# A change to a kernel

A Trainium2 kernel in raw Bass for eight cores. Each change is traced through the code before it is run; then its result is given, and at the end why.

## The inputs

From the reference program:

~~~python
kernel_name = 'mk_seq_postln_d1_jaxref_1024_dd55cb'
def setup_inputs(seed: int = 0):
    np.random.seed(seed)
    _w = jnp.asarray
    def _L0_attn_setup():
        import jax, jax.numpy as jnp
        import numpy as np
        B, S, HID = (2, 2048, 1024)
        NH, NKV, D = (16, 4, 64)
        SCALE = 1.0 / np.sqrt(D).astype(np.float32)
        SOFTCAP = 30.0
        WINDOW = 1024
        NEG = -1e+30
        key = jax.random.key(seed)
        kx, kq, kk, kv, ko = jax.random.split(key, 5)
        std = 0.02
        return {'x': jax.random.normal(kx, (B, S, HID), jnp.float32), 'Wq': jax.random.normal(kq, (NH * D, HID), jnp.float32) * std, 'Wk': jax.random.normal(kk, (NKV * D, HID), jnp.float32) * std, 'Wv': jax.random.normal(kv, (NKV * D, HID), jnp.float32) * std, 'Wo': jax.random.normal(ko, (HID, NH * D), jnp.float32) * std}
    _L0_attn_in = _L0_attn_setup()
    def _L0_ffn_setup():
        import jax, jax.numpy as jnp
        import numpy as np
        EPS = 1e-05
        def _quantize(W):
            gamma = jnp.mean(jnp.abs(W))
            return jnp.clip(jnp.round(W / (gamma + EPS)), -1.0, 1.0)
        key = jax.random.key(seed)
        k_x, k_w1, k_b1, k_w2, k_b2 = jax.random.split(key, 5)
        n_embd = 1024
        d_ff = 4 * n_embd
        B, S = (4, 4096)
        bound1 = 1.0 / np.sqrt(n_embd)
        bound2 = 1.0 / np.sqrt(d_ff)
        x = jax.random.normal(k_x, (B, S, n_embd), dtype=jnp.float32)
        W1 = jax.random.uniform(k_w1, (d_ff, n_embd), jnp.float32, -bound1, bound1)
        b1 = jax.random.uniform(k_b1, (d_ff,), jnp.float32, -bound1, bound1)
        W2 = jax.random.uniform(k_w2, (n_embd, d_ff), jnp.float32, -bound2, bound2)
        b2 = jax.random.uniform(k_b2, (n_embd,), jnp.float32, -bound2, bound2)
        return {'x': x, 'W1': W1, 'b1': b1, 'W2': W2, 'b2': b2}
    _L0_ffn_in = _L0_ffn_setup()
    _d = {
        "L0_attn_x": _L0_attn_in["x"],
        "L0_attn_Wq": _L0_attn_in["Wq"],
        "L0_attn_Wk": _L0_attn_in["Wk"],
        "L0_attn_Wv": _L0_attn_in["Wv"],
        "L0_attn_Wo": _L0_attn_in["Wo"],
        "L0_ffn_W1": _L0_ffn_in["W1"],
        "L0_ffn_b1": _L0_ffn_in["b1"],
        "L0_ffn_W2": _L0_ffn_in["W2"],
        "L0_ffn_b2": _L0_ffn_in["b2"],
    }
    _x0 = _d["L0_attn_x"]
    _d["L0_attn_x"] = jax.random.normal(jax.random.fold_in(jax.random.key(seed), 1), (4, 4096, 1024), dtype=_x0.dtype)
    del _x0
    return _d
~~~

## The kernel

This version passes the check below. Parts that the changes do not touch are left out, as marked.

~~~python
import numpy as np
import ml_dtypes
from contextlib import ExitStack
import concourse.bass as bass
import concourse.mybir as mybir
from concourse.bass_utils import run_bass_kernel_spmd
F32 = mybir.dt.float32
BF16 = mybir.dt.bfloat16
FP8 = mybir.dt.float8e4
AF = mybir.ActivationFunctionType
ALU = mybir.AluOpType
AX = mybir.AxisListType
NEG = -1.0e30
ROUND = 12582912.0
B, S, DM = 4, 4096, 1024
NH, NKV, HD = 16, 4, 64
WINDOW = 1024
QTOK = 2048
CTX = 3072
DCH = DM // 128
NCB = CTX // 512
NBLK = QTOK // 512
NREL = 9
CTXCH = CTX // 128
DFF = 4096
NFC = DFF // 128
EPS = 1e-5
QCNT = float(DM * DFF)
NUNIT = 32
NTILE = NUNIT * NREL
NCHUNK = NTILE // 3
NSLOT = 130
NRING = 6
NPASS = 64
NQO = 2
def spread(slots, first, per, items):
    for n, item in enumerate(items):
        slots[first + int(n / per)].append(item)
def f1_items(k):
    return [("f1", k, fc) for fc in range(NFC)]
def f2_items(k, lo, hi):
    return [("f2", k, dc * 4 + q) for dc in range(lo, hi) for q in range(4)]
def wo_items(k):
    return [("wo", k, hc) for hc in range(DCH)]
def k_item(cb, p):
    return ("k", cb, p)
def v_items(cb):
    return [("v", cb, 0), ("v", cb, 1)]
def q_items(cb, half):
    return [("q", cb, half * 4 + j) for j in range(4)]
def unit(u):
    blk, rest = divmod(u, 8)
    p, j = divmod(rest, 4)
    return blk, p, blk * 4 + j
PROLOGUE = (q_items(2, 0) + [("k", 0, 0), ("s", 0, 0), ("s", 1, 0)] + v_items(0)
            + [("s", 2, 0), ("s", 3, 0), ("k", 1, 0), ("s", 4, 0)])
SQRT_OF = {("st1", 0): 0, ("st1", 1): 1, ("st2", 0): 2, ("st1", 2): 3, ("st2", 1): 4,
           ("st1", 3): 5, ("st2", 2): 6, ("st2", 3): 7}
COST = {"gamma": 1.25, "cast1": 0.5, "center": 0.8, "rstd1": 3.4, "norm1": 0.8, "scale1": 0.8, "clip": 0.8}
ROOM = (2.6, 3.8, 1.3)
EARLY = ("norm1",)
def plan():
    fill = [[] for _ in range(NSLOT)]
    spread(fill, 0, 2, [k_item(2, 0)] + v_items(1) + v_items(2))
    spread(fill, 3, 1.63,
           [k_item(0, 1), k_item(1, 1), k_item(2, 1)] + q_items(2, 1)
           + [k_item(3, 0)] + v_items(3) + q_items(3, 0) + [k_item(3, 1)]
# ... lines 68 to 75 left out
    for dc in range(1, 4):
        first += wo_items(1)[3 * dc - 3:3 * dc] + f2_items(0, dc, dc + 1)
    first += f2_items(0, 4, 5) + [("st1", 1, 0), ("st1", 1, 1)] + f2_items(0, 5, 8)
    spread(fill, 51, 2.25, first)
    spread(fill, 70, 3.3,
           f1_items(1)[:6] + [("st2", 0, 0), ("st2", 0, 1)] + f1_items(1)[6:]
           + f2_items(1, 0, 1) + wo_items(2) + f2_items(1, 1, 4)
           + [("st1", 2, 0), ("st1", 2, 1)] + f2_items(1, 4, 8))
    late = (f1_items(2)[:6] + [("st2", 1, 0), ("st2", 1, 1)] + f1_items(2)[6:]
            + f2_items(2, 0, 1) + wo_items(3) + f2_items(2, 1, 4)
            + [("st1", 3, 0), ("st1", 3, 1)] + f2_items(2, 4, 8)
            + f1_items(3)[:6] + [("st2", 2, 0), ("st2", 2, 1)] + f1_items(3)[6:]
            + f2_items(3, 0, 8) + [("st2", 3, 0), ("st2", 3, 1)])
    spread(fill, 93, 4, late)
    where = {item: c for c in range(NSLOT) for item in fill[c]}
    aux = [[] for _ in range(NSLOT)]
    used = [0.0] * NSLOT
    def pack(first, tasks, over=0.0):
        c = first
        for task in tasks:
            while used[c] + COST[task[0]] > ROOM[c % 3] + over and c < NSLOT - 1:
                c += 1
            aux[c].append(task)
            used[c] += COST[task[0]]
    sqrt_at, square_at = {}, {}
    for k in range(NBLK):
# ... lines 102 to 105 left out
        if k == 0:
            pack(c, [("center", k, dc) for dc in range(DCH)], 4.0)
        sqrt_at[c + 1] = SQRT_OF[("st1", k)]
        pack(c + 1, [("rstd1", k, 0)], 4.0)
        pack(c + 2, [("norm1", k, dc) for dc in range(DCH)], 2.2)
        assert all(("norm1", k, dc) not in aux[n] for dc in range(DCH)
                   for n in range(where[("f1", k, 0)], NSLOT))
        if k == 0:
            pack(where[("f1", k, 0)], [("scale1", k, dc) for dc in range(DCH)])
        c = where[("st2", k, 1)] + (1 if k < 3 else 0)
        sqrt_at[c] = SQRT_OF[("st2", k)]
        aux[c + (1 if k < 3 else 0)].append(("rstd2", k, 0))
    pack(2, [("gamma", i, 0) for i in range(32)])
    aux[19].append(("thr", 0, 0))
    for n, i in enumerate(range(32, NPASS)):
        pack(20 + n * 4 // 5, [("gamma", i, 0)], 1.3)
    assert all(("gamma", 31, 0) not in aux[c] for c in range(19, NSLOT))
    assert all(("gamma", 63, 0) not in aux[c] for c in range(46, NSLOT))
    aux[46].append(("thr", 1, 0))
    for n, i in enumerate(range(32, NPASS)):
        pack(47 + n // 2, [("clip", i, 0)], 0.5)
    return fill, aux, sqrt_at, square_at
FILL, AUX, SQRT_AT, SQUARE_AT = plan()
WHERE = {item: c for c in range(NSLOT) for item in FILL[c]}
AUX_AT = {task: c for c in range(NSLOT) for task in AUX[c]}
def group_table():
    groups, scalar_n, vector_n = {}, 0, 0
    order = [(item, "v") for item in PROLOGUE if item[0] != "s"]
    for c in range(NSLOT):
        for pos, item in enumerate(FILL[c]):
            few = len(FILL[c]) < 3
            order.append((item, "s" if item[0] == "f1" and pos in (0, 2) and not few else "v"))
    n = 0
    for item, who in order:
        if item[0] == "f2" and item[2] % 4:
            groups[item] = groups[(item[0], item[1], item[2] // 4 * 4)]
            continue
        if who == "s":
            scalar_n += 1
            groups[item] = (n, "s", scalar_n)
        else:
            vector_n += 1
            groups[item] = (n, "v", vector_n)
        n += 1
    return groups
GROUP = group_table()
BY_INDEX = {v[0]: v for v in GROUP.values()}
def tile_table():
    tiles, last = {}, []
    for c in range(NSLOT):
        for kind, k, j in FILL[c]:
            if kind == "wo":
                key = ("wo", k, j)
            elif kind == "f1":
                key = ("f1", k, j // 2)
            elif kind == "f2":
                key = ("f2", k, j // 2)
            else:
                continue
            if key not in tiles:
                tiles[key] = len(last)
                last.append(0)
            last[tiles[key]] = GROUP[(kind, k, j)][0]
    return tiles, last
TILES, TILE_LAST = tile_table()
QUANT_AT = ([20 + n * 5 // 6 for n in range(32)] + [47 + n * 3 // 5 for n in range(32)])
def sync_order():
    at = {GROUP[item][0]: c for item, c in WHERE.items()}
    free = max(WHERE[("k", 5, 1)], WHERE[("q", 5, 3)]) + 1
    loads = []
    for i in range(NPASS):
        loads.append((AUX_AT[("gamma", i - 4, 0)] if i >= 4 else -1, "gamma", i, 0))
        loads.append((QUANT_AT[max(i - 3, 0)], "quant", i, 0))
    for (kind, k, t), m in TILES.items():
        key = at[TILE_LAST[m - NRING]] if m >= NRING else free
        if k == 0 and kind != "wo":
            key = max(key, QUANT_AT[(0 if kind == "f1" else 32) + 2 * t + 1] + 1)
        loads.append((key, kind, k, t))
    loads.append((AUX_AT[("gamma", NPASS - 1, 0)] + 1, "x", 1, 0))
    loads.append((WHERE[("wo", 2, 0)] - 2, "x", 2, 0))
    loads.append((WHERE[("wo", 3, 0)] - 2, "x", 3, 0))
    return sorted(loads, key=lambda load: load[0])
SEMS = ("consts", "xf0", "xf1", "xcast", "lds", "vrl", "bl", "gwk", "gwv", "gwq0", "gwq1", "xb0", "xb1", "xb2", "xb3", "wos",
        "qin0", "qin1", "qin2", "qin3", "q1red", "gpart", "thr", "vch",
        "qld0", "qld1", "qld2", "q2cmp", "qout0", "qout1", "xc", "xn", "xc2", "sq1", "qclip",
        "score", "tanh", "expd", "pv", "normd", "g", "ga", "gd",
        "w0", "w1", "w2", "w3", "w4", "w5", "xl0", "xl1",
        "cast1", "cast2", "var", "sqd", "rs1", "rs2", "x2b", "gch", "ln2o", "ln2v", "ost0", "ost1", "ost3")
def build_nc():
    nc = bass.Bass("TRN2", target_bir_lowering=False)
    xP = nc.dram_tensor("xP", [NCB, 128, DCH * 512], F32, kind="ExternalInput").ap()
    wqP = nc.dram_tensor("wqP", [2, 128, DCH * 512], F32, kind="ExternalInput").ap()
    wkP = nc.dram_tensor("wkP", [128, DCH * 256], F32, kind="ExternalInput").ap()
    wvP = nc.dram_tensor("wvP", [128, DCH * 256], F32, kind="ExternalInput").ap()
    woP = nc.dram_tensor("woP", [DCH, 128, DCH * 128], F32, kind="ExternalInput").ap()
    w1P = nc.dram_tensor("w1P", [32, 128, 1024], F32, kind="ExternalInput").ap()
    w2P = nc.dram_tensor("w2P", [32, 128, 1024], F32, kind="ExternalInput").ap()
    b1c = nc.dram_tensor("b1c", [128, NFC], F32, kind="ExternalInput").ap()
    b2c = nc.dram_tensor("b2c", [128, DCH], F32, kind="ExternalInput").ap()
    trimask = nc.dram_tensor("trimask", [128, 1024], BF16, kind="ExternalInput").ap()
    identin = nc.dram_tensor("identin", [128, 128], BF16, kind="ExternalInput").ap()
    validrep = nc.dram_tensor("validrep", [128, CTXCH * 64], BF16, kind="ExternalInput").ap()
    outP = nc.dram_tensor("outP", [NBLK, 128, DCH * 512], F32, kind="ExternalOutput").ap()
    wob = nc.dram_tensor("wob", [DCH, 128, DCH * 128], BF16).ap()
    w1q = nc.dram_tensor("w1q", [16, 128, 2048], FP8).ap()
    w2q = nc.dram_tensor("w2q", [16, 128, 2048], FP8).ap()
    es = ExitStack()
    with es:
        sem = {name: es.enter_context(nc.semaphore(name)) for name in SEMS}
        sb = lambda name, shape, dt: es.enter_context(nc.sbuf_tensor(name, shape, dt))
        ps = lambda name, shape: es.enter_context(nc.psum_tensor(name, shape, F32))
# ... lines 217 to 220 left out
        ones_bf = sb("ones_bf", [128, 128], BF16)
# ... lines 222 to 229 left out
        KT = sb("KT", [128, 2 * CTX], BF16)
        Vv = sb("Vv", [128, CTXCH * 256], BF16)
        vrep = sb("vrep", [128, CTXCH * 64], BF16)
        QT = sb("QT", [128, NBLK * DCH * 512], BF16)
        QT_r = QT[:].rearrange("p (b c q) -> p b c q", b=NBLK, c=DCH)
# ... lines 235 to 239 left out
        rstd1 = sb("rstd1", [128, 512], F32)
        mean2 = sb("mean2", [128, 512], F32)
        rstd2 = sb("rstd2", [128, 512], F32)
        var_sb = sb("var_sb", [128, 512], F32)
# ... lines 244 to 246 left out
        with ExitStack() as early:
            sbe = lambda name, shape, dt: early.enter_context(nc.sbuf_tensor(name, shape, dt))
# ... lines 249 to 263 left out
        sq2 = sb("sq2", [128, DCH * 512], BF16)
        x2 = [x2a, x2b_t]
        ring8 = [r[:].bitcast(FP8) for r in ring]
        spsP = [ps(f"spsP{i}", [128, 1024]) for i in range(2)]
        pvO = ps("pvO", [128, 512])
        pvD = ps("pvD", [128, 512])
        gps = [ps(f"gps{i}", [128, 512]) for i in range(2)]
        xbuf_of = {2: (0, 0), 0: (1, 16), 1: (2, 16), 3: (3, 16), 4: (1, 32), 5: (2, 32)}
        def g_done(item):
            return GROUP[item][0] + 1
        def weight(tile, fc_or_dc):
            return ring8[TILES[tile] % NRING][:, fc_or_dc * 128:(fc_or_dc + 1) * 128]
        def p_sync(sync):
            def load_tile(kind, k, t):
                m = TILES[(kind, k, t)]
                if m >= NRING:
                    sync.wait_ge(sem["g"], TILE_LAST[m - NRING] + 1)
                else:
                    sync.wait_ge(sem["g"], max(g_done(("k", 5, 1)), g_done(("q", 5, 3))))
                if kind == "wo" and k == 0:
                    sync.wait_ge(sem["wos"], 16 * DCH)
                if kind == "wo":
                    dst, src = ring[m % NRING][:, :], wob[t]
                else:
                    item = t if kind == "f1" else 16 + t
                    if k == 0:
                        for n in (2 * item, 2 * item + 1):
                            sync.wait_ge(sem[f"qout{n % NQO}"], 16 * (n // NQO + 1))
                    dst, src = ring8[m % NRING][:, :], (w1q if kind == "f1" else w2q)[t]
                sync.dma_start(dst, src).then_inc(sem[f"w{m % NRING}"], 16)
            def x_load(k):
                if k >= 2:
                    sync.wait_ge(sem[f"ost{k % 2}"], 16 * (k // 2))
                if k == 1:
                    sync.wait_ge(sem["q1red"], NPASS)
                sync.dma_start(x2[k % 2][:, :], xP[k + 2]).then_inc(sem[f"xl{k % 2}"], 16)
            def gamma_load(i):
                if i >= 4:
                    sync.wait_ge(sem["q1red"], i - 3)
                src = w1P[i] if i < 32 else w2P[i - 32]
                sync.dma_start(qin[i % 4][:, :], src).then_inc(sem[f"qin{i % 4}"], 16)
            def quant_load(i):
                if i == 0:
                    sync.wait_ge(sem["q1red"], 30)
                if i >= 3:
                    sync.wait_ge(sem["q2cmp"], i - 2)
                src = w1P[i] if i < 32 else w2P[i - 32]
                sync.dma_start(qld[i % 3][:, :], src).then_inc(sem[f"qld{i % 3}"], 16)
            for h in range(2):
                c = slice(h * 2048, (h + 1) * 2048)
                sync.dma_start(x2a[:, c], xP[2][:, c]).then_inc(sem[f"xf{h}"], 16)
            sync.dma_start(id_sb[:, :], identin).then_inc(sem["lds"], 16)
            sync.dma_start(tri_sb[:, :], trimask).then_inc(sem["lds"], 16)
            sync.dma_start(b1_sb[:, :], b1c).then_inc(sem["bl"], 16)
            sync.dma_start(b2_sb[:, :], b2c).then_inc(sem["bl"], 16)
            sync.wait_ge(sem["gwk"], 16)
            sync.dma_start(vrep[:, :], validrep).then_inc(sem["vrl"], 16)
            sync.wait_ge(sem["xb2"], 16)
            for _, kind, a, b in sync_order():
                if kind == "gamma":
                    gamma_load(a)
                elif kind == "quant":
                    quant_load(a)
                elif kind == "x":
                    x_load(a)
                else:
                    load_tile(kind, a, b)
            for dc in range(DCH):
                sync.wait_ge(sem["ln2v"], dc + 1)
                sync.dma_start(outP[3][:, dc * 512:(dc + 1) * 512],
                               x2[1][:, dc * 512:(dc + 1) * 512]).then_inc(sem["ost3"], 16)
            sync.wait_ge(sem["ost0"], 16 * 2)
            sync.wait_ge(sem["ost1"], 16)
            sync.wait_ge(sem["ost3"], 16 * DCH)
        def p_gpsimd(gpsimd):
            ch = [0]
            def chain(ins):
                ins.then_inc(sem["gch"], 1)
                ch[0] += 1
                gpsimd.wait_ge(sem["gch"], ch[0])
            def xb_load(cb):
                buf, count = xbuf_of[cb]
                if cb == 4:
                    gpsimd.wait_ge(sem["g"], g_done(("k", 0, 1)))
                    gpsimd.wait_ge(sem["q1red"], 6)
                elif cb == 5:
                    gpsimd.wait_ge(sem["g"], g_done(("k", 1, 1)))
                    gpsimd.wait_ge(sem["q1red"], 14)
                gpsimd.dma_start(xb[buf][:, :], xP[cb]).then_inc(sem[f"xb{buf}"], 16)
# ... lines 353 to 382 left out
            def ln1_center(k):
                gpsimd.wait_ge(sem["gd"], GROUP[("st1", k, 0)][2])
                xk = x2[k % 2]
                for dc in range(DCH):
                    c = slice(dc * 512, (dc + 1) * 512)
                    gpsimd.tensor_tensor(xk[:, c], xk[:, c], mean1[:, :], ALU.subtract
                                         ).then_inc(sem["xc"], 1)
            def ln1_scale(k):
                xk = x2[k % 2]
                for dc in range(DCH):
                    c = slice(dc * 512, (dc + 1) * 512)
                    gpsimd.wait_ge(sem["x2b"], DCH * k + dc + 1)
                    gpsimd.tensor_tensor(xk[:, c], xk[:, c], rstd1[:, :], ALU.mult
                                         ).then_inc(sem["xn"], 1)
            def ln2_out(k):
                gpsimd.wait_ge(sem["rs2"], k + 1)
                xk = x2[k % 2]
                for dc in range(DCH):
                    c = slice(dc * 512, (dc + 1) * 512)
                    chain(gpsimd.tensor_tensor(xk[:, c], xk[:, c], mean2[:, :], ALU.subtract))
                    gpsimd.tensor_tensor(xk[:, c], xk[:, c], rstd2[:, :], ALU.mult
                                         ).then_inc(sem["ln2o"], 1)
                gpsimd.wait_ge(sem["ln2o"], (k + 1) * DCH)
                gpsimd.dma_start(outP[k], xk[:, :]).then_inc(sem[f"ost{k % 2}"], 16)
            def ln2_center(k):
                gpsimd.wait_ge(sem["gd"], GROUP[("st2", k, 0)][2])
                xk = x2[k % 2]
                for dc in range(DCH):
                    c = slice(dc * 512, (dc + 1) * 512)
                    gpsimd.tensor_tensor(xk[:, c], xk[:, c], mean2[:, :], ALU.subtract
                                         ).then_inc(sem["xc2"], 1)
            for i in range(NPASS):
                quantize(i)
            ln1_center(1)
            ln1_scale(1)
            ln2_out(0)
            ln1_center(2)
            ln1_scale(2)
            ln2_out(1)
            ln1_center(3)
            ln1_scale(3)
            ln2_out(2)
            ln2_center(3)
        def p_tensor(tensor):
            def bank(item):
                n = GROUP[item][0]
                if n >= 2:
                    _, who, count = BY_INDEX[n - 2]
                    tensor.wait_ge(sem["ga" if who == "s" else "gd"], count)
                return gps[n % 2]
            def evacuated(item):
                _, who, count = GROUP[item]
                tensor.wait_ge(sem["ga" if who == "s" else "gd"], count)
            def have_x(cb):
                buf, count = xbuf_of[cb]
                if cb != 2:
                    tensor.wait_ge(sem[f"xb{buf}"], count)
                return xb[buf]
            def tile_in(tile):
                m = TILES[tile]
                tensor.wait_ge(sem[f"w{m % NRING}"], 16 * (m // NRING + 1))
            def proj_k(cb, p):
                x = have_x(cb)
                tensor.wait_ge(sem["gwk"], 16)
                out = bank(("k", cb, p))
                for dc in range(DCH):
                    mm = tensor.matmul(out[:, :], wk_bf[:, dc * 256 + p * 128: dc * 256 + p * 128 + 128],
                                       x[:, dc * 512:(dc + 1) * 512],
                                       start=(dc == 0), stop=(dc == DCH - 1))
                mm.then_inc(sem["g"], 1)
            def proj_v(cb, h):
                x = have_x(cb)
                tensor.wait_ge(sem["gwv"], 16)
                out = bank(("v", cb, h))
                for t in range(2):
                    tc = 2 * h + t
                    for dc in range(DCH):
                        mm = tensor.matmul(out[:, t * 256:(t + 1) * 256],
                                           x[:, dc * 512 + tc * 128: dc * 512 + tc * 128 + 128],
                                           wv_bf[:, dc * 256:(dc + 1) * 256],
                                           start=(dc == 0), stop=(dc == DCH - 1))
                mm.then_inc(sem["g"], 1)
            def proj_q(cb, ch):
                x = have_x(cb)
                tensor.wait_ge(sem[f"gwq{ch // 4}"], 16)
                out = bank(("q", cb, ch))
                for dc in range(DCH):
                    if cb == 2 and ch == 0:
                        tensor.wait_ge(sem["xcast"], dc + 1)
                    c0 = dc * 512 + (ch % 4) * 128
                    mm = tensor.matmul(out[:, :], wq_h[ch // 4][:, c0:c0 + 128],
                                       x[:, dc * 512:(dc + 1) * 512],
                                       start=(dc == 0), stop=(dc == DCH - 1))
                mm.then_inc(sem["g"], 1)
            def wo(k, hc):
                tile_in(("wo", k, hc))
                if hc == 0:
                    tensor.wait_ge(sem["normd"], 8 * (k + 1))
                w = ring[TILES[("wo", k, hc)] % NRING]
                out = bank(("wo", k, hc))
                for jc in range(DCH):
                    mm = tensor.matmul(out[:, :], w[:, jc * 128:(jc + 1) * 128], QT_r[:, k, jc, :],
                                       start=(jc == 0), stop=(jc == DCH - 1))
                mm.then_inc(sem["g"], 1)
            def gamma_sums(w):
                tensor.wait_ge(sem["gpart"], w + 1)
                out = bank(("gam", w, 0))
                tensor.matmul(out[:, 0:16], ones_f32[:, :], gpart[:, w * 16:(w + 1) * 16],
                              start=True, stop=True).then_inc(sem["g"], 1)
            def stats(kind, k, which):
                if kind == "st1":
                    s = sem["cast1" if which == 0 else "sq1"]
                else:
                    s = sem["cast2"]
                sq = sq1 if kind == "st1" else sq2
                out = bank((kind, k, which))
                for dc in range(DCH):
                    tensor.wait_ge(s, DCH * k + dc + 1)
                    rhs = QT_r[:, k, dc, :] if which == 0 else sq[:, dc * 512:(dc + 1) * 512]
                    mm = tensor.matmul(out[:, :], ones_bf[:, :], rhs,
                                       start=(dc == 0), stop=(dc == DCH - 1))
                mm.then_inc(sem["g"], 1)
            def ffn1(k, fc):
                tile = ("f1", k, fc // 2)
                tile_in(tile)
                out = bank(("f1", k, fc))
                for dc in range(DCH):
                    if fc == 0:
                        tensor.wait_ge(sem["x2b"], DCH * k + dc + 1)
                    mm = tensor.matmul(out[:, :], weight(tile, (fc % 2) * 8 + dc), QT_r[:, k, dc, :],
                                       start=(dc == 0), stop=(dc == DCH - 1))
                mm.then_inc(sem["g"], 1)
            def ffn2(k, j):
                dc, q = divmod(j, 4)
# ... lines 517 to 520 left out
                    evacuated(("f1", k, NFC - 2))
                out = bank(("f2", k, dc * 4)) if q == 0 else gps[GROUP[("f2", k, j)][0] % 2]
                for i in range(8):
                    fc = q * 8 + i
                    mm = tensor.matmul(out[:, :], weight(tile, fc % 16),
                                       hT[:, fc * 512:(fc + 1) * 512],
                                       start=(fc == 0), stop=(fc == NFC - 1))
                if q == 3:
                    mm.then_inc(sem["g"], 1)
            def item(it):
                kind, k, j = it
                if kind == "k":
                    proj_k(k, j)
                elif kind == "v":
                    proj_v(k, j)
                elif kind == "q":
                    proj_q(k, j)
                elif kind == "wo":
                    wo(k, j)
                elif kind == "gam":
                    gamma_sums(k)
                elif kind == "f1":
                    ffn1(k, j)
                elif kind == "f2":
                    ffn2(k, j)
                else:
                    stats(kind, k, j)
            def scores(T):
# ... lines 549 to 567 left out
                if edge:
                    moff = 0 if t == 0 else 512
                    for par in range(2):
                        mm = tensor.matmul(out[:, par * 512:(par + 1) * 512], id_sb[:, :],
                                           tri_sb[:, moff:moff + 512], start=False, stop=True)
                mm.then_inc(sem["score"], 1)
            def pv(c):
                u, third = divmod(c, 3)
# ... lines 576 to 578 left out
                    tensor.wait_ge(sem["normd"], u)
                P = Pst[c % 2]
# ... lines 581 to 623 left out
        def p_scalar(scalar):
            def relu(it):
                _, k, fc = it
                n = GROUP[it][0]
                scalar.wait_ge(sem["bl"], 16 * 2)
                scalar.wait_ge(sem["g"], n + 1)
                scalar.activation(hT[:, fc * 512:(fc + 1) * 512], gps[n % 2][:, :], AF.Relu,
                                  bias=b1_sb[:, fc:fc + 1], scale=1.0).then_inc(sem["ga"], 1)
            def squares(k):
                for dc in range(DCH):
                    scalar.wait_ge(sem["cast1"], DCH * k + dc + 1)
                    scalar.activation(sq1[:, dc * 512:(dc + 1) * 512], QT_r[:, k, dc, :], AF.Square
                                      ).then_inc(sem["sq1"], 1)
            def sigma(n):
                scalar.wait_ge(sem["var"], n + 1)
                scalar.activation(sig_sb[:, :], var_sb[:, :], AF.Sqrt).then_inc(sem["sqd"], 1)
            def tanh(T):
                scalar.wait_ge(sem["score"], T + 1)
                if T % 3 == 0 and T >= 3:
                    scalar.wait_ge(sem["expd"], T // 3)
                scalar.activation(Tst[:, (T % 3) * 1024:(T % 3 + 1) * 1024], spsP[T % 2][:, :],
                                  AF.Tanh, scale=1.0 / 240.0).then_inc(sem["tanh"], 1)
            scalar.wait_ge(sem["consts"], 1)
            for c in range(NSLOT):
                if c < NCHUNK:
                    for T in range(3 * c, 3 * c + 3):
                        tanh(T)
                if c >= 1 and len(FILL[c - 1]) > 2 and GROUP[FILL[c - 1][2]][1] == "s":
                    relu(FILL[c - 1][2])
                if c < NCHUNK:
                    scalar.wait_ge(sem["tanh"], 3 * c + 3)
                    if c >= 2:
                        scalar.wait_ge(sem["pv"], c - 1)
                    scalar.activation(Pst[c % 2][:, :], Tst[:, :], AF.Exp, bias=cm30[:, :],
                                      scale=30.0).then_inc(sem["expd"], 1)
                if FILL[c] and GROUP[FILL[c][0]][1] == "s":
                    relu(FILL[c][0])
                if c in SQUARE_AT:
                    squares(SQUARE_AT[c])
                if c in SQRT_AT:
                    sigma(SQRT_AT[c])
        def p_vector(vector):
            ch = [0]
            def chain(ins):
                ins.then_inc(sem["vch"], 1)
                ch[0] += 1
                vector.wait_ge(sem["vch"], ch[0])
            cq = [0]
            def normalize(u):
                blk, p, qt = unit(u)
                q0 = (qt % 4) * 128
                vector.wait_ge(sem["pv"], 3 * (u + 1))
                vector.reciprocal(den_sb[:, 0:256], pvD[:, 0:256])
                chain(vector.reciprocal(den_sb[:, 256:512], pvD[:, 256:512]))
                vector.tensor_tensor(
                    QT_r[:, qt // 4, p * 4:(p + 1) * 4, q0:q0 + 128],
                    pvO[:].rearrange("p (c q) -> p c q", c=4),
                    den_sb[:].rearrange("p (c q) -> p c q", c=4), ALU.mult
                ).then_inc(sem["normd"], 1)
            def gamma_reduce(i):
                vector.wait_ge(sem[f"qin{i % 4}"], 16 * (i // 4 + 1))
                vector.tensor_reduce(
                    qred[:, (i % 32) * 8:(i % 32) * 8 + 8], qin[i % 4][:].rearrange("p (a x) -> p a x", a=8),
                    AX.X, ALU.add, apply_absolute_value=True).then_inc(sem["q1red"], 1)
            def gamma_parts(w):
                vector.wait_ge(sem["q1red"], 32 * (w + 1))
                vector.tensor_reduce(
                    gpart[:, w * 16:(w + 1) * 16],
                    qred[:, :].rearrange("p (a x) -> p a x", a=16),
                    AX.X, ALU.add).then_inc(sem["gpart"], 1)
            def thresholds(w):
                chain(vector.tensor_scalar(lim[:, w:w + 1], gsum[:, w:w + 1], 1.0 / QCNT, EPS,
                                           ALU.mult, ALU.add))
                vector.tensor_single_scalar(nlim[:, w:w + 1], lim[:, w:w + 1], -1.0, ALU.mult)
                vector.reciprocal(inv[:, w:w + 1], lim[:, w:w + 1]).then_inc(sem["thr"], 1)
            def cast1(k, dc):
                xk = x2[k % 2]
                c = slice(dc * 512, (dc + 1) * 512)
                if dc == 0:
                    vector.wait_ge(sem["gd"], GROUP[("wo", k, DCH - 1)][2])
                vector.tensor_copy(QT_r[:, k, dc, :], xk[:, c]).then_inc(sem["cast1"], 1)
            def clip(i):
                vector.wait_ge(sem[f"qld{i % 3}"], 16 * (i // 3 + 1))
                vector.tensor_scalar(qld[i % 3][:, :], qld[i % 3][:, :], lim[:, 1:2], nlim[:, 1:2],
                                     ALU.min, ALU.max).then_inc(sem["qclip"], 1)
            def center(k, dc):
                c = slice(dc * 512, (dc + 1) * 512)
                vector.tensor_tensor(x2[k % 2][:, c], x2[k % 2][:, c], mean1[:, :], ALU.subtract
                                     ).then_inc(sem["xc"], 1)
            def scale1(k, dc):
                c = slice(dc * 512, (dc + 1) * 512)
                vector.tensor_tensor(x2[k % 2][:, c], x2[k % 2][:, c], rstd1[:, :], ALU.mult
                                     ).then_inc(sem["xn"], 1)
            def cast2(k, dc):
                xk = x2[k % 2]
                c = slice(dc * 512, (dc + 1) * 512)
                vector.wait_ge(sem["gd"], GROUP[("f2", k, dc * 4)][2])
                chain(vector.tensor_copy(QT_r[:, k, dc, :], xk[:, c]))
                vector.tensor_tensor(sq2[:, c], QT_r[:, k, dc, :], QT_r[:, k, dc, :], ALU.mult
                                     ).then_inc(sem["cast2"], 1)
            def rstd_1(k):
                vector.wait_ge(sem["sqd"], SQRT_OF[("st1", k)] + 1)
                if k >= 1:
                    vector.wait_ge(sem["xn"], DCH * k)
                vector.reciprocal(rstd1[:, :], sig_sb[:, :]).then_inc(sem["rs1"], 1)
            def norm1(k, dc):
                xk = x2[k % 2]
                c = slice(dc * 512, (dc + 1) * 512)
                if dc == 0:
                    vector.wait_ge(sem["rs1"], k + 1)
                vector.wait_ge(sem["xc"], DCH * k + dc + 1)
                vector.tensor_tensor(QT_r[:, k, dc, :], xk[:, c], rstd1[:, :], ALU.mult
                                     ).then_inc(sem["x2b"], 1)
            def rstd_2(k):
                vector.wait_ge(sem["sqd"], SQRT_OF[("st2", k)] + 1)
                vector.reciprocal(rstd2[:, :], sig_sb[:, :]).then_inc(sem["rs2"], 1)
                if k < 3:
                    return
                vector.wait_ge(sem["rs2"], k + 1)
                xk = x2[k % 2]
                for dc in range(DCH):
                    c = slice(dc * 512, (dc + 1) * 512)
                    vector.wait_ge(sem["xc2"], dc + 1)
                    vector.tensor_tensor(xk[:, c], xk[:, c], rstd2[:, :], ALU.mult
                                         ).then_inc(sem["ln2v"], 1)
            def evacuate(it):
                kind, k, j = it
                n = GROUP[it][0]
                src = gps[n % 2]
                if kind == "f2" and j % 4 != 3:
                    return
                vector.wait_ge(sem["g"], n + 1)
                if kind == "k":
                    vector.tensor_copy(KT[:, j * CTX + k * 512: j * CTX + k * 512 + 512], src[:, :]
                                       ).then_inc(sem["gd"], 1)
                elif kind == "v":
                    vector.tensor_copy(Vv[:, (k * 4 + 2 * j) * 256: (k * 4 + 2 * j) * 256 + 512],
                                       src[:, :]).then_inc(sem["gd"], 1)
                elif kind == "q":
                    vector.tensor_copy(QT_r[:, k - 2, j, :], src[:, :]).then_inc(sem["gd"], 1)
                elif kind == "wo":
                    if j == 0 and k >= 1:
                        vector.wait_ge(sem[f"xl{k % 2}"], 16 * ((k + 1) // 2))
                    xs = x2[k % 2][:, j * 512:(j + 1) * 512]
                    vector.tensor_tensor(xs, src[:, :], xs, ALU.add).then_inc(sem["gd"], 1)
                elif kind == "gam":
                    vector.tensor_reduce(
                        gsum[:, k:k + 1], src[:, 0:16], AX.X, ALU.add).then_inc(sem["gd"], 1)
                    vector.wait_ge(sem["gd"], GROUP[it][2])
                elif kind == "f1":
                    vector.wait_ge(sem["bl"], 16 * 2)
                    vector.tensor_scalar(hT[:, j * 512:(j + 1) * 512], src[:, :],
                                         b1_sb[:, j:j + 1], 0.0, ALU.add, ALU.max
                                         ).then_inc(sem["gd"], 1)
                elif kind == "f2":
                    dc = j // 4
                    xs = x2[k % 2][:, dc * 512:(dc + 1) * 512]
                    vector.wait_ge(sem["xn"], DCH * k + dc + 1)
                    vector.scalar_tensor_tensor(xs, src[:, :], b2_sb[:, dc:dc + 1], xs,
                                                ALU.add, ALU.add).then_inc(sem["gd"], 1)
                    cast2(k, dc)
                else:
                    mean = mean1 if kind == "st1" else mean2
                    if j == 0:
                        if kind == "st2" and k >= 1:
                            vector.wait_ge(sem["ln2o"], DCH * k)
                        vector.tensor_single_scalar(mean[:, :], src[:, :], 1.0 / DM, ALU.mult
                                                    ).then_inc(sem["gd"], 1)
                        vector.wait_ge(sem["gd"], GROUP[it][2])
                    else:
                        m = SQRT_OF[(kind, k)]
                        if m >= 1:
                            vector.wait_ge(sem["rs1"], sum(1 for key, o in SQRT_OF.items()
                                                           if o < m and key[0] == "st1"))
                            vector.wait_ge(sem["rs2"], sum(1 for key, o in SQRT_OF.items()
                                                           if o < m and key[0] == "st2"))
                        chain(vector.tensor_tensor(var_sb[:, :], mean[:, :], mean[:, :], ALU.mult))
                        vector.scalar_tensor_tensor(var_sb[:, :], src[:, :], 1.0 / DM, var_sb[:, :],
                                                    ALU.mult, ALU.subtract).then_inc(sem["gd"], 1)
                        vector.wait_ge(sem["gd"], GROUP[it][2])
                        vector.tensor_scalar(var_sb[:, :], var_sb[:, :], 0.0, EPS, ALU.max, ALU.add
                                             ).then_inc(sem["var"], 1)
            def side_work(task):
                kind, k, j = task
                if kind == "gamma":
                    gamma_reduce(k)
                elif kind == "thr":
                    thresholds(k)
                elif kind == "rstd1":
                    rstd_1(k)
                elif kind == "cast1":
                    cast1(k, j)
                elif kind == "norm1":
                    norm1(k, j)
                elif kind == "center":
                    center(k, j)
                elif kind == "scale1":
                    scale1(k, j)
                elif kind == "clip":
                    clip(k)
                else:
                    rstd_2(k)
# ... lines 826 to 834 left out
                    evacuate(it)
            for c in range(NSLOT):
                for w in range(2):
                    if ("gam", w, 0) in FILL[c]:
                        gamma_parts(w)
                for task in AUX[c]:
                    if task[0] in EARLY:
                        side_work(task)
                for it in FILL[c][:2]:
                    if GROUP[it][1] == "v":
                        evacuate(it)
                first = 1 if c % 3 == 2 and AUX[c] and AUX[c][0][0] == "gamma" else 0
                for task in AUX[c][:first]:
                    side_work(task)
                if c % 3 == 2 and c < NCHUNK:
                    normalize(c // 3)
                for it in FILL[c][2:]:
                    if GROUP[it][1] == "v":
                        evacuate(it)
                for task in AUX[c][first:]:
                    if task[0] not in EARLY:
                        side_work(task)
        with nc.Block() as blk:
            blk.sync(p_sync)
            blk.gpsimd(p_gpsimd)
            blk.tensor(p_tensor)
            blk.vector(p_vector)
            blk.scalar(p_scalar)
    return nc
_NC = None
def _get_nc():
    global _NC
    if _NC is None:
        _NC = build_nc()
    return _NC
def _rows(a, lead):
    return a.reshape(lead, 128, -1).transpose(1, 0, 2)
def _host_inputs(inputs):
# ... lines 873 to 901 left out
    trim = np.ascontiguousarray(
        np.concatenate([np.tile(m0, (1, 4)), np.tile(m8, (1, 4))],
# ... lines 904 to 927 left out
def kernel(**inputs):
    nc = _get_nc()
    in_maps = _host_inputs(inputs)
    res = run_bass_kernel_spmd(nc, in_maps, core_ids=list(range(8)))
    out = np.empty((B, S, DM), dtype=np.float32)
    for c in range(8):
        b, h = c // 2, c % 2
        o = res.results[c]["outP"].reshape(NBLK, 128, DCH, 512)
        out[b, h * QTOK:(h + 1) * QTOK, :] = o.transpose(0, 3, 2, 1).reshape(QTOK, DM)
    return out
~~~

## The check

Each version is built for the chip and then run in the instruction-level simulator with its race detector on. The run must end, and the outputs must be finite and agree with the reference within bounds. A version can fail by a data race, a semaphore race, a deadlock, NaN or inf, wrong values, a read of memory that it has not written, or a refusal by the build. The simulator fills memory that was never written with NaN and refuses most reads of bytes that still belong to an earlier tile.

## Change 1, to the kernel above

~~~diff
--- before.py
+++ after.py
@@ -29,10 +29,11 @@
 NUNIT = 32
 NTILE = NUNIT * NREL
 NCHUNK = NTILE // 3
-NSLOT = 130
+NSLOT = 133
 NRING = 6
 NPASS = 64
 NQO = 2
+POOL_LAST = 5
 def spread(slots, first, per, items):
     for n, item in enumerate(items):
         slots[first + int(n / per)].append(item)
@@ -55,7 +56,7 @@
 PROLOGUE = (q_items(2, 0) + [("k", 0, 0), ("s", 0, 0), ("s", 1, 0)] + v_items(0)
             + [("s", 2, 0), ("s", 3, 0), ("k", 1, 0), ("s", 4, 0)])
 SQRT_OF = {("st1", 0): 0, ("st1", 1): 1, ("st2", 0): 2, ("st1", 2): 3, ("st2", 1): 4,
-           ("st1", 3): 5, ("st2", 2): 6, ("st2", 3): 7}
+           ("st1", 3): 5, ("st2", 2): 6}
 COST = {"gamma": 1.25, "cast1": 0.5, "center": 0.8, "rstd1": 3.4, "norm1": 0.8, "scale1": 0.8, "clip": 0.8}
 ROOM = (2.6, 3.8, 1.3)
 EARLY = ("norm1",)
@@ -85,7 +86,10 @@
             + f2_items(2, 0, 1) + wo_items(3) + f2_items(2, 1, 4)
             + [("st1", 3, 0), ("st1", 3, 1)] + f2_items(2, 4, 8)
             + f1_items(3)[:6] + [("st2", 2, 0), ("st2", 2, 1)] + f1_items(3)[6:]
-            + f2_items(3, 0, 8) + [("st2", 3, 0), ("st2", 3, 1)])
+            + f2_items(3, 0, 1))
+    for dc in range(1, DCH):
+        late += f2_items(3, dc, dc + 1) + [("last", 3, dc - 1)]
+    late += [("last", 3, DCH - 1)]
     spread(fill, 93, 4, late)
     where = {item: c for c in range(NSLOT) for item in fill[c]}
     aux = [[] for _ in range(NSLOT)]
@@ -112,9 +116,10 @@
                    for n in range(where[("f1", k, 0)], NSLOT))
         if k == 0:
             pack(where[("f1", k, 0)], [("scale1", k, dc) for dc in range(DCH)])
-        c = where[("st2", k, 1)] + (1 if k < 3 else 0)
-        sqrt_at[c] = SQRT_OF[("st2", k)]
-        aux[c + (1 if k < 3 else 0)].append(("rstd2", k, 0))
+        if k < 3:
+            c = where[("st2", k, 1)] + 1
+            sqrt_at[c] = SQRT_OF[("st2", k)]
+            aux[c + 1].append(("rstd2", k, 0))
     pack(2, [("gamma", i, 0) for i in range(32)])
     aux[19].append(("thr", 0, 0))
     for n, i in enumerate(range(32, NPASS)):
@@ -137,6 +142,8 @@
             order.append((item, "s" if item[0] == "f1" and pos in (0, 2) and not few else "v"))
     n = 0
     for item, who in order:
+        if item[0] == "last":
+            continue
         if item[0] == "f2" and item[2] % 4:
             groups[item] = groups[(item[0], item[1], item[2] // 4 * 4)]
             continue
@@ -170,7 +177,7 @@
 TILES, TILE_LAST = tile_table()
 QUANT_AT = ([20 + n * 5 // 6 for n in range(32)] + [47 + n * 3 // 5 for n in range(32)])
 def sync_order():
-    at = {GROUP[item][0]: c for item, c in WHERE.items()}
+    at = {GROUP[item][0]: c for item, c in WHERE.items() if item in GROUP}
     free = max(WHERE[("k", 5, 1)], WHERE[("q", 5, 3)]) + 1
     loads = []
     for i in range(NPASS):
@@ -190,7 +197,7 @@
         "qld0", "qld1", "qld2", "q2cmp", "qout0", "qout1", "xc", "xn", "xc2", "sq1", "qclip",
         "score", "tanh", "expd", "pv", "normd", "g", "ga", "gd",
         "w0", "w1", "w2", "w3", "w4", "w5", "xl0", "xl1",
-        "cast1", "cast2", "var", "sqd", "rs1", "rs2", "x2b", "gch", "ln2o", "ln2v", "ost0", "ost1", "ost3")
+        "cast1", "cast2", "var", "sqd", "rs1", "rs2", "x2b", "gch", "ln2o", "ln2v", "lsum", "lsq", "lmean", "lmsq", "lvar", "lsd", "ost0", "ost1", "ost3", "ost4")
 def build_nc():
     nc = bass.Bass("TRN2", target_bir_lowering=False)
     xP = nc.dram_tensor("xP", [NCB, 128, DCH * 512], F32, kind="ExternalInput").ap()
@@ -328,13 +335,14 @@
                     x_load(a)
                 else:
                     load_tile(kind, a, b)
-            for dc in range(DCH):
+            for dc in range(0, DCH, 2):
                 sync.wait_ge(sem["ln2v"], dc + 1)
                 sync.dma_start(outP[3][:, dc * 512:(dc + 1) * 512],
                                x2[1][:, dc * 512:(dc + 1) * 512]).then_inc(sem["ost3"], 16)
             sync.wait_ge(sem["ost0"], 16 * 2)
             sync.wait_ge(sem["ost1"], 16)
-            sync.wait_ge(sem["ost3"], 16 * DCH)
+            sync.wait_ge(sem["ost3"], 16 * DCH // 2)
+            sync.wait_ge(sem["ost4"], 16 * DCH // 2)
         def p_gpsimd(gpsimd):
             ch = [0]
             def chain(ins):
@@ -404,10 +412,10 @@
                                          ).then_inc(sem["ln2o"], 1)
                 gpsimd.wait_ge(sem["ln2o"], (k + 1) * DCH)
                 gpsimd.dma_start(outP[k], xk[:, :]).then_inc(sem[f"ost{k % 2}"], 16)
-            def ln2_center(k):
-                gpsimd.wait_ge(sem["gd"], GROUP[("st2", k, 0)][2])
-                xk = x2[k % 2]
-                for dc in range(DCH):
+            def last_center():
+                gpsimd.wait_ge(sem["lmean"], 1)
+                xk = x2[1]
+                for dc in range(POOL_LAST):
                     c = slice(dc * 512, (dc + 1) * 512)
                     gpsimd.tensor_tensor(xk[:, c], xk[:, c], mean2[:, :], ALU.subtract
                                          ).then_inc(sem["xc2"], 1)
@@ -422,7 +430,7 @@
             ln1_center(3)
             ln1_scale(3)
             ln2_out(2)
-            ln2_center(3)
+            last_center()
         def p_tensor(tensor):
             def bank(item):
                 n = GROUP[item][0]
@@ -527,9 +535,24 @@
                                        start=(fc == 0), stop=(fc == NFC - 1))
                 if q == 3:
                     mm.then_inc(sem["g"], 1)
+            def last_stats(dc):
+                c = slice(dc * 512, (dc + 1) * 512)
+                if dc == 0:
+                    tensor.wait_ge(sem["normd"], NUNIT)
+                tensor.wait_ge(sem["cast2"], DCH * 3 + dc + 1)
+                mm = tensor.matmul(pvO[:, :], ones_bf[:, :], QT_r[:, 3, dc, :],
+                                   start=(dc == 0), stop=(dc == DCH - 1))
+                if dc == DCH - 1:
+                    mm.then_inc(sem["lsum"], 1)
+                mm = tensor.matmul(pvD[:, :], ones_bf[:, :], sq2[:, c],
+                                   start=(dc == 0), stop=(dc == DCH - 1))
+                if dc == DCH - 1:
+                    mm.then_inc(sem["lsq"], 1)
             def item(it):
                 kind, k, j = it
-                if kind == "k":
+                if kind == "last":
+                    last_stats(j)
+                elif kind == "k":
                     proj_k(k, j)
                 elif kind == "v":
                     proj_v(k, j)
@@ -648,7 +671,7 @@
                 if c < NCHUNK:
                     for T in range(3 * c, 3 * c + 3):
                         tanh(T)
-                if c >= 1 and len(FILL[c - 1]) > 2 and GROUP[FILL[c - 1][2]][1] == "s":
+                if c >= 1 and len(FILL[c - 1]) > 2 and FILL[c - 1][2][0] == "f1" and GROUP[FILL[c - 1][2]][1] == "s":
                     relu(FILL[c - 1][2])
                 if c < NCHUNK:
                     scalar.wait_ge(sem["tanh"], 3 * c + 3)
@@ -656,12 +679,23 @@
                         scalar.wait_ge(sem["pv"], c - 1)
                     scalar.activation(Pst[c % 2][:, :], Tst[:, :], AF.Exp, bias=cm30[:, :],
                                       scale=30.0).then_inc(sem["expd"], 1)
-                if FILL[c] and GROUP[FILL[c][0]][1] == "s":
+                if FILL[c] and FILL[c][0][0] == "f1" and GROUP[FILL[c][0]][1] == "s":
                     relu(FILL[c][0])
                 if c in SQUARE_AT:
                     squares(SQUARE_AT[c])
                 if c in SQRT_AT:
                     sigma(SQRT_AT[c])
+            scalar.wait_ge(sem["rs2"], 3)
+            scalar.wait_ge(sem["xn"], DCH * 4)
+            scalar.wait_ge(sem["lsum"], 1)
+            scalar.activation(var_sb[:, :], pvO[:, :], AF.Square, scale=1.0 / DM
+                              ).then_inc(sem["lmsq"], 1)
+            scalar.wait_ge(sem["lvar"], 1)
+            scalar.activation(rstd1[:, :], var_sb[:, :], AF.Sqrt).then_inc(sem["lsd"], 1)
+            for dc in range(1, DCH, 2):
+                scalar.wait_ge(sem["ln2v"], dc + 1)
+                scalar.dma_start(outP[3][:, dc * 512:(dc + 1) * 512],
+                                 x2[1][:, dc * 512:(dc + 1) * 512]).then_inc(sem["ost4"], 16)
         def p_vector(vector):
             ch = [0]
             def chain(ins):
@@ -737,17 +771,40 @@
             def rstd_2(k):
                 vector.wait_ge(sem["sqd"], SQRT_OF[("st2", k)] + 1)
                 vector.reciprocal(rstd2[:, :], sig_sb[:, :]).then_inc(sem["rs2"], 1)
-                if k < 3:
-                    return
-                vector.wait_ge(sem["rs2"], k + 1)
-                xk = x2[k % 2]
+            def last_norm():
+                xk = x2[1]
+                def center_last(dc):
+                    c = slice(dc * 512, (dc + 1) * 512)
+                    vector.tensor_tensor(xk[:, c], xk[:, c], mean2[:, :], ALU.subtract
+                                         ).then_inc(sem["vch"], 1)
+                    ch[0] += 1
+                vector.wait_ge(sem["ln2o"], DCH * 3)
+                vector.wait_ge(sem["lsum"], 1)
+                vector.tensor_single_scalar(mean2[:, :], pvO[:, :], 1.0 / DM, ALU.mult
+                                            ).then_inc(sem["lmean"], 1)
+                vector.wait_ge(sem["lsq"], 1)
+                vector.wait_ge(sem["lmsq"], 1)
+                chain(vector.scalar_tensor_tensor(var_sb[:, :], pvD[:, :], 1.0 / DM, var_sb[:, :],
+                                                  ALU.mult, ALU.subtract))
+                vector.tensor_scalar(var_sb[:, :], var_sb[:, :], 0.0, EPS, ALU.max, ALU.add
+                                     ).then_inc(sem["lvar"], 1)
+                vector.wait_ge(sem["lmean"], 1)
+                center_last(POOL_LAST)
+                vector.wait_ge(sem["lsd"], 1)
+                chain(vector.reciprocal(rstd2[:, :], rstd1[:, :]))
+                for dc in range(POOL_LAST + 1, DCH):
+                    center_last(dc)
+                vector.wait_ge(sem["vch"], ch[0])
                 for dc in range(DCH):
                     c = slice(dc * 512, (dc + 1) * 512)
-                    vector.wait_ge(sem["xc2"], dc + 1)
+                    if dc < POOL_LAST:
+                        vector.wait_ge(sem["xc2"], dc + 1)
                     vector.tensor_tensor(xk[:, c], xk[:, c], rstd2[:, :], ALU.mult
                                          ).then_inc(sem["ln2v"], 1)
             def evacuate(it):
                 kind, k, j = it
+                if kind == "last":
+                    return
                 n = GROUP[it][0]
                 src = gps[n % 2]
                 if kind == "f2" and j % 4 != 3:
@@ -841,7 +898,7 @@
                     if task[0] in EARLY:
                         side_work(task)
                 for it in FILL[c][:2]:
-                    if GROUP[it][1] == "v":
+                    if it[0] == "last" or GROUP[it][1] == "v":
                         evacuate(it)
                 first = 1 if c % 3 == 2 and AUX[c] and AUX[c][0][0] == "gamma" else 0
                 for task in AUX[c][:first]:
@@ -849,11 +906,12 @@
                 if c % 3 == 2 and c < NCHUNK:
                     normalize(c // 3)
                 for it in FILL[c][2:]:
-                    if GROUP[it][1] == "v":
+                    if it[0] == "last" or GROUP[it][1] == "v":
                         evacuate(it)
                 for task in AUX[c][first:]:
                     if task[0] not in EARLY:
                         side_work(task)
+            last_norm()
         with nc.Block() as blk:
             blk.sync(p_sync)
             blk.gpsimd(p_gpsimd)
~~~

### Trace

1. Hunks in order.
 - `NSLOT` goes from 130 to 133, and `POOL_LAST = 5` is new.
 - `SQRT_OF` loses `("st2", 3)`.
 - In `plan`, the tail of `late` becomes f2 groups with `("last", 3, dc)` items between them; the st2 sqrt and rstd2 placement is kept only for k < 3.
 - `group_table` skips "last", and `sync_order` filters on GROUP.
 - SEMS gains lsum, lsq, lmean, lmsq, lvar, lsd and ost4.
 - p_sync stores even chunks only and waits on ost3 and ost4.
 - p_gpsimd: `last_center` covers chunks 0 to 4.
 - p_tensor: `last_stats` writes pvO and pvD.
 - p_scalar: guards on "f1", a tail with Square, Sqrt and odd-chunk DMAs.
 - p_vector: `last_norm` replaces the k = 3 part of `rstd_2`, with guards for "last".

2. Slots. Before the tail, `late` has 32+2+4+8+12+2+16+32+2 = 110 items, then 32 f2 items and 8 "last" items, 150 in all. `first + int(n / per)` gives 93 + int(149/4) = 130, inside NSLOT = 133. The first 114 items (through f2(3,0)) keep their slots, so the f1 positions that choose "s" or "v" do not move: slot 120 still holds items 108 to 111.

3. Could a "last" key reach GROUP? `groups` has none.
 - Scalar tests `FILL[c][0][0] == "f1"` before the lookup, and the same for index 2.
 - Vector tests `it[0] == "last" or ...`, and `evacuate` returns before `n = GROUP[it][0]`.
 - `tile_table` takes `continue`; `sync_order` filters.
 - Tensor's `item` dispatches "last" first.
 The tensor main loop is left out, as is part of plan; nothing printed looks up a missing key.
 `where[("st2", k, 1)]` is now under `if k < 3`, and the var order sums never ask for ("st2", 3).

4. Group numbering. The two removed st2 groups were the final ones, and "last" takes no number, so the gps bank alternation and gd counts of the earlier groups stand. f2(3,dc) still waits through `bank` for group n-2.

5. `last_stats` and the attention banks. Does it overwrite pvO or pvD while normalize(31) reads them? `tensor.wait_ge(sem["normd"], NUNIT)` needs 32, one increment per unit, posted by the multiply that reads pvO and follows both pvD reciprocals, the second of which is chained. Each tensor is 512 fp32, one bank, so the two accumulation groups interleave in different banks; the start matmul of one does not clear the other's bits. First trip: dc = 0 starts both. Middle trip, dc = 3: waits cast2 >= 28. Last, dc = 7: cast2 >= 32, stop, then lsum and lsq.

6. Can tensor wedge on cast2? `late` puts ("last", 3, dc-1) after f2 dc. cast2(3, dc-1) needs only g of f2(dc-1), which was issued earlier; vector reaches it in the same order. For the final item, f2(3,7) has already posted g. The cycle is absent. sq2's former readers were st2(2,1), whose g vector awaited in its evacuation before any cast2(3).

7. Scalar tail, var_sb. Previous reader on Scalar is sigma(6). `scalar.wait_ge(sem["rs2"], 3)` follows rstd_2(2), which waits sqd >= 7, so sigma(6) has finished. There are three rs2 increments, k = 0, 1, 2. Square writes (pvO/1024)^2; vector waits `lmsq` before `pvD/DM - var_sb`, chained, then max and EPS, lvar. Scalar's Sqrt waits lvar. The formula is the same variance as before.

8. Reuse of rstd1 for sigma. Readers: norm1 on vector, scale1(0) on vector, ln1_scale(1..3) on GpSimd. xn totals 8 + 24 = 32, and scalar waits `DCH * 4`. ln1_scale(3) waits x2b up to 32, covering norm1(3). So Sqrt overwrites it only after all of those have finished. Vector waits lsd before the reciprocal into rstd2.

9. mean2 and rstd2 against ln2_out(2) on GpSimd: `vector.wait_ge(sem["ln2o"], DCH * 3)` needs all 24 final multiplies, each following a chained subtract. That replaces the wait that the removed st2(3,0) evacuation made. GpSimd does not depend on lmean before ln2_out(2), so no cycle follows.

10. Centering. GpSimd takes chunks 0..4 after lmean. x2[1] was last written by f2(3,dc) evacuations, each awaited through gd in cast2, and the chained copy has read it; lmean comes later on vector. Vector takes 5, then 6 and 7. `center_last` increments vch and `ch[0]`, so the chained reciprocal waits for chunk 5 as well, and `vector.wait_ge(sem["vch"], ch[0])` covers 6 and 7. The multiplies wait xc2 >= 1..5 for chunks 0..4. All eight chunks are centered once and scaled once.

11. Stores. sync waits ln2v 1, 3, 5, 7 for chunks 0, 2, 4, 6; scalar waits 2, 4, 6, 8 for 1, 3, 5, 7. Each semaphore collects 4 x 16 = 64, which equals `16 * DCH // 2`. Separate ost3 and ost4 keep the streams apart, and both are awaited in full. A DMA on the scalar queue is HWDGE, legal.

12. pvO after lsum: vector runs `tensor_single_scalar(mean2, pvO)` after ln2o and lsum; scalar runs `activation(var_sb, pvO, AF.Square)` after rs2, xn and lsum. Is anything ordering these two? None: lmean is not awaited by scalar, and lmsq is awaited by vector only after the mean2 instruction is issued. Both can start on lsum at once and read the same bank and quadrants. The Trainium skill's PSUM page says that a ScalarE read against a VectorE read of one bank and quadrant raises a collision on hardware. So this is a real chip hazard. Whether the check reports it is another matter: no byte is written by either access, so it is no data race in the read/write sense, and values in the simulator would be unaffected. The printed code has no other pair of engines reading one bank at once to compare with. It stays open.

13. PSUM elsewhere: tensor's last pvD matmul may still run while pvO is read, but that is another bank. pvD is read only by vector after lsq. Each vector instruction has one PSUM input. `gps` is untouched by the tail.

14. Weighing. Counts, slots, waits on reused var_sb, rstd1, mean2, rstd2, pvO and pvD all close. Deadlock, missing writes and wrong values find no support. The riskiest new access is the unordered pair of reads of pvO in step 12; it would fail as a bank conflict if the detector counts two reads, and otherwise nothing stops the run. Since both only read data completed by `mm.then_inc(sem["lsum"], 1)`, the likelier forecast is that the version passes, with the bank conflict as the main alternative.

Verdict before the run: it passes the check (chance of passing: 64 in 100).

### Result

The version failed with a data race.

~~~text
PsumBankConflict: PSUM bank conflict (core 0): DVE READ(pvO) and the earlier Activation READ(pvO) both use PSUM bank 4, partitions 0-31, and nothing orders them: the earlier instruction is Activation instruction #476 and engine DVE is only synchronized with Activation instructions through #475.
Prior Instruction I-10003 : ACT Activation out=[dt.float32@var_sb_set:[[512, 128], [1, 512]]] in=[dt.float32@pvO_set:[[512, 128], [1, 512]], 0, 0.0009765625, 0] func=ActivationFunctionType.Square  update:S[lmsq]++1
Current Instruction I-8779 : DVE TensorScalarPtr out=[dt.float32@mean2_set:[[512, 128], [1, 512]]] in=[dt.float32@pvO_set:[[512, 128], [1, 512]], 0.0009765625] op0=AluOpType.mult reverse0=False op1=AluOpType.bypass reverse1=False apply_transpose=False is_tensor_scalar_addr=False is_scalar_tensor_tensor=False is_tensor_tensor_scan=False negate_second_output=False  update:S[lmean]++1
~~~

## Trying a fix

Step 12 found it: Activation #476, the Square, and the DVE mean2 write both read `pvO`, bank 4, after `lsum`; DVE knows Activation only through #475. The reads need an order. Waiting for `lmean` before Square suffices, since vector already waits for `lmsq` afterwards.

~~~diff
--- before.py
+++ after.py
@@ -689,4 +689,5 @@
             scalar.wait_ge(sem["xn"], DCH * 4)
             scalar.wait_ge(sem["lsum"], 1)
+            scalar.wait_ge(sem["lmean"], 1)
             scalar.activation(var_sb[:, :], pvO[:, :], AF.Square, scale=1.0 / DM
                               ).then_inc(sem["lmsq"], 1)
~~~

`lmean` is posted when the vector read of `pvO` completes, so Square then starts strictly later. No cycle arises: the mean needs only `ln2o` and `lsum`, neither of which depends on the scalar tail. No count or allocation changes. `pvD` is in another bank and read only by vector. The remaining risk is a second fault in the tail's reuse of `rstd1` or `var_sb`, or in left-out lines; the printed waits cover both buffers. Chance of passing: 91 in 100.

The patched version passed the check.

The pass confirms that a wait on `lmean` before the Square orders the two reads of `pvO` without closing a cycle. It cures the fault, since those two reads can no longer run together, though the patched version was not run on a chip. Square can no longer overlap the mean's read, and through `lmean` it now also waits for the `ln2o` count that the mean waits for. Square stays on Scalar, and the printed tail shows no second pair to mend.

## Why change 1 failed

The rule is that no two engines may access one PSUM bank in the same 32-partition quadrant at the same time, two reads included. It comes from the Trainium skill's PSUM page, and the check applies it to any such pair that nothing orders.

Before the change, Vector alone took the st2 mean and variance from `gps`, so no second engine read those sums.

On a chip. Overlapping reads of this kind raise error 1004 and mostly return wrong data, by the same page. This kernel on a chip: not run.

The trace in hindsight. Step 12 found the exact pair and the missing order, but then set against them that "no byte is written by either access, so it is no data race in the read/write sense". That narrow sense does not decide what the check reports. The result files its `PsumBankConflict` of two reads under data race, and the PSUM page that step 12 cites includes two reads.

The step's remark about no other pair to compare with was no reason to leave it open. Step 14 then ranked a pass above a fault whose missing order step 12 had already shown.

Recounted, the other numbers hold: 110 and 150 items, last slot 130, `xn` 32, `ln2o` 24, and 64 on each of `ost3` and `ost4`. Step 6 says that `cast2(3, dc-1)` "needs only g of f2(dc-1)", but the f2 evacuation before it also waits for `xn`. `ln1_scale(3)` posts that count without needing the tail, so no cycle follows. The trace named no second fault, and the patched version, which adds only the one wait, met none.

To carry over. When a change lets two engines access one PSUM bank in the same quadrant, look for a wait that orders one access before the other; without it the pair is a bank conflict, even if both only read and whether or not they touch the same bytes.
